# A change to a kernel

A Trainium2 kernel in Tile. Each change is traced through the code before it is run; then its result is given, and at the end why.

## The inputs

From the reference program:

~~~python
kernel_name = 'mk_conv_preact_d4_conv_nchw128_4a3cc7'
~~~

The reference program's inputs, by name, type and shape:

~~~text
x: float32 [8, 128, 64, 64]
L0_conv_conv_w: float32 [64, 64, 3, 3]
L0_conv_conv_b: float32 [64]
L0_conv_expand_w: float32 [64, 128]
L0_conv_concat_w: float32 [128, 64]
L0_conv_concat_b: float32 [64]
L0_conv_ln_g: float32 [64]
L0_conv_ln_b: float32 [64]
L0_conv_in_w: float32 [64, 256]
L0_conv_in_b: float32 [256]
L0_conv_conv1d_w: float32 [3, 128]
L0_conv_conv1d_b: float32 [128]
L0_conv_xproj_w: float32 [128, 36]
L0_conv_dt_w: float32 [4, 128]
L0_conv_dt_b: float32 [128]
L0_conv_A_log: float32 [128, 16]
L0_conv_D_ssm: float32 [128]
L0_conv_out_w: float32 [128, 64]
L0_conv_out_b: float32 [64]
L1_conv_w_down: float32 [128, 128, 9]
L1_conv_w_up: float32 [128, 128, 9]
L1_conv_w_right: float32 [128, 128, 9]
L1_conv_w_left: float32 [128, 128, 9]
L2_conv_w1: float32 [128, 128, 5, 1]
L2_conv_w3: float32 [128, 1, 3, 1]
L2_conv_w4: float32 [128, 3, 1, 8]
L3_conv_offset_w: float32 [27, 128, 3, 3]
L3_conv_offset_b: float32 [27]
L3_conv_dcn_w: float32 [128, 128, 3, 3]
L3_conv_dcn_b: float32 [128]
L3_conv_gamma: float32 [128]
L3_conv_beta: float32 [128]
~~~

## The kernel

This version passes the check below. Parts that the changes do not touch are left out, as marked.

~~~python
from contextlib import ExitStack
import numpy as np
import concourse.bass as bass
import concourse.tile as tile
from concourse import mybir
from concourse._compat import with_exitstack
from concourse.masks import make_identity
F32 = mybir.dt.float32
I32 = mybir.dt.int32
AF = mybir.ActivationFunctionType
ALU = mybir.AluOpType
PSUM = bass.MemoryType.PSUM
DRAM = bass.MemoryType.DRAM
P = 128
B, C, H, W = 8, 128, 64, 64
HW = H * W
NB2 = B // 2
GC, D, DI, N, R, KC = 64, 64, 128, 16, 4, 3
T = 512
TR = T // W
NCH = HW // T
KK = 9
SIDE = H + 3
NT = HW // P
@with_exitstack
def conv_preact_kernel(ctx: ExitStack, tc: tile.TileContext, a: dict, out: bass.AP):
    nc = tc.nc
    x_in = a["x"].rearrange("b c h w -> b c (h w)")
    y_out = out.rearrange("b c h w -> b c (h w)")
    const = ctx.enter_context(tc.tile_pool(name="const", bufs=1))
    small = ctx.enter_context(tc.tile_pool(name="small", bufs=2))
    dram = ctx.enter_context(tc.tile_pool(name="dram", bufs=1, space=DRAM))
    ident = const.tile([P, P], F32, name="ident")
    make_identity(nc, ident)
    gmat = const.tile([P, P], F32, name="gmat")
    nc.gpsimd.memset(gmat, 0.25)
    gview = gmat.rearrange("p (g q) -> p g q", q=4)
    nc.gpsimd.affine_select(
        out=gview, in_=gview, pattern=[[-4, 32], [0, 4]], compare_op=ALU.is_ge,
        fill=0.0, base=0, channel_multiplier=1,
    )
    nc.gpsimd.affine_select(
        out=gview, in_=gview, pattern=[[4, 32], [0, 4]], compare_op=ALU.is_ge,
        fill=0.0, base=3, channel_multiplier=-1,
    )
    eps = const.tile([P, 1], F32, name="eps")
    nc.gpsimd.memset(eps, 1e-5)
    x1d = [dram.tile([C, HW], F32, name=f"x1d{b}") for b in range(B)]
    x3d = [dram.tile([C, HW], F32, name=f"x3d{b}") for b in range(B)]
    tables = [dram.tile([SIDE * SIDE, 4 * C], F32, name=f"table{b}") for b in range(B)]
    def group_stats(src, psum, tag):
        st = small.tile([P, 8, 6], F32, name="gn_st")
        for i in range(8):
            nc.vector.bn_stats(st[:, i, :], src[:, i * 512 : (i + 1) * 512])
        mv = small.tile([P, 2], F32, name="gn_mv")
        nc.vector.bn_aggr(mv, st.rearrange("p a s -> p (a s)"))
        ps = psum.tile([P, 512], F32, tag=tag, name="gn_ps")
        nc.tensor.matmul(ps[:, 0:1], lhsT=gmat, rhs=mv[:, 0:1], start=True, stop=True)
        gm = small.tile([P, 1], F32, name="gn_mean")
        nc.vector.tensor_copy(gm, ps[:, 0:1])
        dm = small.tile([P, 1], F32, name="gn_dm")
        nc.vector.tensor_sub(dm, mv[:, 0:1], gm)
        vv = small.tile([P, 1], F32, name="gn_vv")
        nc.vector.scalar_tensor_tensor(vv, dm, dm, mv[:, 1:2], ALU.mult, ALU.add)
        nc.tensor.matmul(ps[:, 1:2], lhsT=gmat, rhs=vv, start=True, stop=True)
        sd = small.tile([P, 1], F32, name="gn_sd")
        nc.scalar.activation(sd, ps[:, 1:2], AF.Sqrt, bias=eps)
        rs = small.tile([P, 1], F32, name="gn_rs")
        nc.vector.reciprocal(rs, sd)
        return gm, rs
    def rows(ap):
        return ap.rearrange("p (r w) -> p r w", w=W)
    norm1 = const.tile([P, B, 2], F32, name="norm1")
    layer0(tc, a, ident, gmat, x_in, x1d, norm1)
    big = ctx.enter_context(tc.tile_pool(name="big", bufs=1))
    X = [big.tile([P, NB2, HW], F32, name=f"X{i}") for i in range(2)]
    def slot(b):
        return X[b // NB2][:, b % NB2, :]
    for b in range(B):
        nc.sync.dma_start(slot(b), x1d[b])
        nc.vector.tensor_scalar(
            slot(b), slot(b), norm1[:, b, 0:1], norm1[:, b, 1:2], ALU.subtract, ALU.mult
        )
    layer1(tc, a, X)
    layer2_and_samples(tc, a, ident, slot, x1d, x3d, tables, group_stats, rows)
    layer3(tc, a, ident, eps, slot, x3d, tables, y_out)
def layer0(tc, a, ident, gmat, x_in, x1d, norm1):
    nc = tc.nc
    CH = 2 * T
    CR = CH // W
    NCK = HW // CH
# ... lines 92 to 100 stand in the diff
            for sl, src in parts:
                nc.sync.dma_start(t[sl], src)
            return t
        ALL, LO, HI = slice(0, P), slice(0, 64), slice(64, P)
        both = lambda src: ((LO, src), (HI, src))
        expand_t = load("expand_t", [P, D], (ALL, a["expand_t"]))
        concat_w = load("concat_w", [P, D], (ALL, a["concat_w"]))
        in_w = load("in_w", [P, 2 * DI], *both(a["in_w"]))
        xproj_w = load("xproj_w", [DI, R + 2 * N], (ALL, a["xproj_w"]))
        xdt_t = load("xdt_t", [R, DI], (slice(0, R), a["xdt_t"]))
        dt_w = load("dt_w", [R, DI], (slice(0, R), a["dt_w"]))
        concat_b = load("concat_b", [P, 1], *both(a["concat_b"]))
        ln_g = load("ln_g", [P, 1], *both(a["ln_g"]))
        ln_b = load("ln_b", [P, 1], *both(a["ln_b"]))
        in_b = load("in_b", [DI, 2], (ALL, a["in_b"]))
        c1_w = load("c1_w", [DI, KC], (ALL, a["conv1d_w"]))
        c1_rows = load("c1_rows", [P, KC * DI], (ALL, a["conv1d_rows"].to_broadcast([P, KC * DI])))
        c1_b = load("c1_b", [DI, 1], (ALL, a["conv1d_b"]))
        dt_b = load("dt_b", [DI, 1], (ALL, a["dt_b"]))
        d_ssm = load("d_ssm", [DI, 1], (ALL, a["D_ssm"]))
        a_neg = load("a_neg", [DI, N], (ALL, a["A_log"]))
# ... lines 122 to 135 stand in the diff
                return pg.tile([P, T], F32, tag="g", name=name)
            avg = wp.tile([P, P], F32, name="avg")
            nc.gpsimd.memset(avg, 0.0)
            nc.gpsimd.memset(avg[LO, 0:D], 1.0 / D)
            nc.gpsimd.memset(avg[HI, D:P], 1.0 / D)
            ps = ps_g("ps_ec")
            nc.tensor.matmul(ps[LO, 0:D], lhsT=expand_t, rhs=concat_w, start=True, stop=True)
            ec = wp.tile([D, D], F32, name="ec")
            nc.vector.tensor_copy(ec, ps[LO, 0:D])
            row = wp.tile([D, 1], F32, name="row")
            nc.vector.reduce_sum(row, ec, axis=mybir.AxisListType.X)
            nc.vector.tensor_scalar_mul(row, row, -1.0 / D)
            ecc = wp.tile([D, D], F32, name="ecc")
            nc.vector.tensor_scalar_add(ecc, ec, row)
            ps = ps_g("ps_cb")
            nc.tensor.matmul(ps[:, 0:1], lhsT=avg, rhs=concat_b, start=True, stop=True)
            cbc = wp.tile([P, 1], F32, name="cbc")
            nc.vector.tensor_sub(cbc, concat_b, ps[:, 0:1])
            ps = ps_g("ps_ib")
            for i in range(2):
                nc.tensor.matmul(
                    ps[:, i : i + 1], lhsT=in_w[LO, i * DI : (i + 1) * DI], rhs=ln_b[LO], start=True, stop=True
                )
            nc.vector.tensor_add(in_b, in_b, ps[:, 0:2])
            nc.vector.tensor_scalar_mul(in_w, in_w, ln_g)
            w_k = wp.tile([P, KC, DI], F32, name="w_k")
            nc.vector.tensor_mul(
                w_k, c1_rows.rearrange("p (k i) -> p k i", i=DI), in_w[:, 0:DI].unsqueeze(1).to_broadcast([P, KC, DI])
            )
            b_xc = wp.tile([DI, KC], F32, name="b_xc")
            nc.vector.tensor_copy(b_xc[:, 0:1], c1_w[:, 2:3])
            for i in (1, 2):
                nc.vector.tensor_add(b_xc[:, i : i + 1], b_xc[:, i - 1 : i], c1_w[:, 2 - i : 3 - i])
            nc.vector.tensor_scalar(b_xc, b_xc, in_b[:, 0:1], c1_b, ALU.mult, ALU.add)
            ps = ps_g("ps_dt")
            nc.tensor.matmul(ps[:, 0:DI], lhsT=xdt_t, rhs=dt_w, start=True, stop=True)
            w_dt = wp.tile([DI, DI], F32, name="w_dt")
            nc.vector.tensor_copy(w_dt, ps[:, 0:DI])
            w_bc = wp.tile([DI, 2, 8, N], F32, name="w_bc")
            for i in range(2):
                nc.vector.tensor_copy(
                    w_bc[:, i], xproj_w[:, R + i * N : R + (i + 1) * N].unsqueeze(1).to_broadcast([DI, 8, N])
                )
            nc.scalar.activation(a_neg, a_neg, AF.Exp)
            nc.vector.tensor_scalar_mul(a_neg, a_neg, -1.0)
            quad = wp.tile([P, 32], F32, name="quad")
            nc.vector.tensor_copy(quad, ident[:, 0:32])
            for j in range(1, 4):
                nc.vector.tensor_add(quad, quad, ident[:, 32 * j : 32 * j + 32])
            m_u = wp.tile([P, 4, 8, N], F32, name="m_u")
            nc.vector.tensor_copy(
                m_u, quad.rearrange("p (r d) -> p r d", d=8).unsqueeze(3).to_broadcast([P, 4, 8, N])
            )
            m_dt = wp.tile([P, 4, 8, N], F32, name="m_dt")
            nc.vector.tensor_mul(
                m_dt, m_u, a_neg.unsqueeze(1).unsqueeze(1).to_broadcast([P, 4, 8, N])
            )
            m_y = wp.tile([P, 4, 32], F32, name="m_y")
            nc.gpsimd.memset(m_y, 1.0)
            nc.gpsimd.affine_select(
                out=m_y, in_=m_y, pattern=[[128, 4], [-16, 32]], compare_op=ALU.is_ge,
                fill=0.0, base=0, channel_multiplier=1,
            )
            nc.gpsimd.affine_select(
# ... lines 200 to 222 stand in the diff
                st = w2.tile([P, 8, 6], F32, name="st0")
                def part(i):
                    xs = w2.tile([P, T], F32, name="x_st")
                    nc.sync.dma_start(xs, x_in[b][:, i * T : (i + 1) * T])
                    at_next = lambda: nc.vector.bn_stats(st[:, i, :], xs)
                    return at_next
                def done():
                    mv = w2.tile([P, 2], F32, name="mv0")
# ... lines 231 to 243 stand in the diff
                t0 = 16 * c
                s = S[c] = {}
                lo, hi = max(0, r0 - 1), min(H, r0 + CR + 1)
                first = lo - (r0 - 1)
                n_rows = hi - lo
                def load_x():
                    s["xr"] = w2.tile([P, CR + 2, W], F32, name="xr", bufs=4)
                    nc.sync.dma_start(
                        s["xr"][:, first : first + n_rows, :], x_in[b].rearrange("p (r w) -> p r w", w=W)[:, lo:hi, :]
                    )
                def normalize():
                    gm, rs = norm0[b]
                    s["xn"] = w2.tile([P, CR + 2, W], F32, name="xn", bufs=4)
                    sl = slice(first, first + n_rows)
                    nc.vector.tensor_scalar(s["xn"][:, sl, :], s["xr"][:, sl, :], gm, rs, ALU.subtract, ALU.mult)
# ... lines 259 to 278 stand in the diff
                        nc.gpsimd.memset(q[LO, 0 : KC - 1], 0.0)
                    nc.gpsimd.tensor_mul(q[:, KC - 1 :], s["tc"], s["sq"])
                def t_edge():
                    q = s["q"]
# ... lines 283 to 352 stand in the diff
                def y_mul(h):
                    y = s["y", h]
                    nc.gpsimd.tensor_mul(y, y, s["zs"][:, h])
# ... lines 356 to 364 stand in the diff
                            q0 = r0 + 8 * h
# ... lines 366 to 385 stand in the diff
                    res = res.rearrange("p h t -> p (h t)")
                    nc.gpsimd.tensor_add(res, res, xr)
                    nc.sync.dma_start(x1d[b][:, g * CH : (g + 1) * CH], res)
                def out_stats():
                    if g == 0:
                        s["st"] = w2.tile([P, 8, 6], F32, name="st1")
                    else:
# ... lines 393 to 450 stand in the diff
                if r == 0 and j0 == 0:
                    s["carry", h] = w2.tile([P, 4, 4], F32, name="carry")
                nc.vector.tensor_mul(
                    st["bc"], st["bc"], s["bc", h][:, 0].unsqueeze(1).to_broadcast([P, 2, T])
                )
                hb = st["hb"] = w2.tile([P, 2, T], F32, name="hb", bufs=5)
                for j in (0, 1):
                    if h:
                        start = s["carry", 0][:, r, j0 + j : j0 + j + 1]
                    elif c % NCK:
                        start = S[c - 1]["carry", 1][:, r, j0 + j : j0 + j + 1]
                    else:
                        start = 0.0
                    nc.vector.tensor_tensor_scan(
                        hb[:, j, :], st["da"][:, j, :], st["bc"][:, j, :], start, ALU.mult, ALU.add
                    )
            def step_carry(i):
                c, h, r, j0 = where(i)
                nc.scalar.copy(S[c]["carry", h][:, r, j0 : j0 + 2], steps[i]["hb"][:, :, T - 1])
            def step_weigh(i):
                c, h, r, j0 = where(i)
                hb = steps[i]["hb"]
                nc.gpsimd.tensor_mul(hb, hb, S[c]["bc", h][:, 1].unsqueeze(1).to_broadcast([P, 2, T]))
            def round_sum(i):
                c, h, r, _ = where(i)
                if r == 0:
                    S[c]["ps_y", h] = py.tile([DI, T], F32, name="ps_y")
                for j in range(4):
                    nc.tensor.matmul(
                        S[c]["ps_y", h][32 * j : 32 * j + 32, :],
                        lhsT=m_y[:, r, :],
                        rhs=steps[i + j // 2]["hb"][:, j % 2, :],
                        start=(r == 0), stop=(r == 3),
                    )
            n_steps = 16 * total
# ... lines 486 to 499 stand in the diff
                    step_weigh(i - 1)
                for what in events.pop(i, ()):
# ... lines 502 to 507 stand in the diff
    with ExitStack() as ctx:
        wp = ctx.enter_context(tc.tile_pool(name="l1w", bufs=1))
        pp = ctx.enter_context(tc.tile_pool(name="l1ps", bufs=2, space=PSUM))
        for name in ("w_down", "w_up", "w_right", "w_left"):
            w = wp.tile([P, K, P], F32, name=name)
            nc.sync.dma_start(w, a[name])
            if name in ("w_down", "w_up"):
                views = [v.rearrange("p b (h w) -> p b h w", w=W) for v in X]
            else:
                views = [v.rearrange("p b (h w) -> p b w h", w=W) for v in X]
            reverse = name in ("w_up", "w_left")
            for s in range(1, H):
                cur = H - 1 - s if reverse else s
                prev = cur + 1 if reverse else cur - 1
                for i, v in enumerate(views):
                    ps = pp.tile([P, NB2, W], F32, tag=f"ps{i}", name=f"ps{i}")
                    for k in [PAD] + [k for k in range(K) if k != PAD]:
                        c0, c1 = max(0, PAD - k), min(W, W + PAD - k)
                        nc.tensor.matmul(
                            ps[:, :, c0:c1],
                            lhsT=w[:, k, :],
                            rhs=v[:, :, prev, c0 + k - PAD : c1 + k - PAD],
                            start=(k == PAD),
                            stop=(k == K - 1),
                        )
                    nc.vector.scalar_tensor_tensor(
                        v[:, :, cur, :], ps, 0.0, v[:, :, cur, :], ALU.max, ALU.add
                    )
def layer2_and_samples(tc, a, ident, slot, x1d, x3d, tables, group_stats, rows):
    nc = tc.nc
    with ExitStack() as ctx:
        wp = ctx.enter_context(tc.tile_pool(name="l2w", bufs=1))
        w2 = ctx.enter_context(tc.tile_pool(name="l2", bufs=2))
        pp = ctx.enter_context(tc.tile_pool(name="l2ps", bufs=4, space=PSUM))
        po = ctx.enter_context(tc.tile_pool(name="l2om", bufs=1, space=PSUM))
        w1 = wp.tile([P, 5, P], F32, name="w1")
        nc.sync.dma_start(w1, a["w1"])
        w3 = wp.tile([P, 3], F32, name="w3")
        nc.sync.dma_start(w3, a["w3"])
        w4s = wp.tile([P, 3, 8], F32, name="w4s")
        nc.sync.dma_start(w4s, a["w4"])
        w4 = wp.tile([P, 3, P], F32, name="w4")
        for k in range(3):
            nc.vector.tensor_copy(
                w4[:, k, :].rearrange("p (i g) -> p i g", g=8),
                w4s[:, k, :].unsqueeze(1).to_broadcast([P, 16, 8]),
            )
        offw = wp.tile([P, KK, 3 * KK], F32, name="offw")
        nc.sync.dma_start(offw, a["offset_w"])
        offb = wp.tile([3 * KK, 1], F32, name="offb")
        nc.sync.dma_start(offb, a["offset_b"])
        base_i = wp.tile([P, NT, 3, 3, 2], I32, name="base_i")
        for half in range(2):
            sl = slice(half * 64, half * 64 + 64)
            nc.gpsimd.iota(
                base_i[sl, :, :, :, 0], pattern=[[2, NT], [1, 3], [0, 3]],
                base=half - 1, channel_multiplier=0,
            )
            nc.gpsimd.iota(
                base_i[sl, :, :, :, 1], pattern=[[0, NT], [0, 3], [1, 3]],
                base=-1, channel_multiplier=1,
            )
        base = wp.tile([P, NT, 2 * KK], F32, name="base")
        nc.vector.tensor_copy(base, base_i.rearrange("p t i j c -> p t (i j c)"))
        zero = wp.tile([SIDE, 2, C], F32, name="zero")
        nc.gpsimd.memset(zero, 0.0)
        for b in range(B):
            tab = tables[b].rearrange("(y x) (q c) -> x y q c", x=SIDE, c=C)
            for q in range(4):
                gone = []
                for d in (q // 2, q % 2):
                    gone.append([(0, 2 - d), (2 - d + H, SIDE)])
# ... lines 580 to 587 left out
        t1 = wp.tile([P, H + 2, W], F32, name="t1")
        nc.gpsimd.memset(t1, 0.0)
        for b in range(B):
# ... lines 591 to 597 left out
            gm, rs = group_stats(xb, pp, "ps")
            xf = w2.tile([P, HW], F32, tag="xn", name="xn2", bufs=1)
            nc.vector.tensor_scalar(xf, xb, gm, rs, ALU.subtract, ALU.mult)
            xn = rows(xf)
            for g in range(NCH):
                r0 = g * TR
                ps = pp.tile([P, TR, W], F32, tag="ps", name="ps_t1")
                for k in (2, 0, 1, 3, 4):
                    o0, o1 = max(0, 2 - k - r0), min(TR, H + 2 - k - r0)
                    i0 = r0 + k - 2
                    nc.tensor.matmul(
                        ps[:, o0:o1, :],
                        lhsT=w1[:, k, :],
                        rhs=xn[:, i0 + o0 : i0 + o1, :],
# ... lines 612 to 614 left out
                nc.scalar.copy(t1[:, 1 + r0 : 1 + r0 + TR, :], ps)
            for g in range(NCH):
                r0 = g * TR
                t3 = w2.tile([P, TR, W], F32, name="t3")
                nc.vector.tensor_scalar_mul(t3, t1[:, r0 : r0 + TR, :], w3[:, 0:1])
                for k in (1, 2):
                    nc.vector.scalar_tensor_tensor(
                        t3, t1[:, r0 + k : r0 + k + TR, :], w3[:, k : k + 1], t3,
                        ALU.mult, ALU.add,
                    )
                ps = pp.tile([P, TR, W], F32, tag="ps", name="ps_t4")
                for k in (1, 0, 2):
                    dx = 2 * (k - 1)
                    c0, c1 = max(0, -dx), min(W, W - dx)
                    nc.tensor.matmul(
                        ps[:, :, c0:c1],
                        lhsT=w4[:, k, :],
                        rhs=xn[:, r0 : r0 + TR, c0 + dx : c1 + dx],
# ... lines 633 to 639 left out
            gm, rs = group_stats(xb, pp, "ps")
            xf = w2.tile([P, HW], F32, tag="xn", name="xn3", bufs=1)
            nc.vector.tensor_scalar(xf, xb, gm, rs, ALU.subtract, ALU.mult)
            xn = rows(xf)
            tab = tables[b].rearrange("(y x) (q c) -> x y q c", x=SIDE, c=C)
            for t0 in range(0, NT, 4):
                ps = pp.tile([P, 4, P], F32, tag="ps", name="ps_tok")
# ... lines 647 to 650 left out
                nc.scalar.copy(tok, ps)
                for q in range(4):
                    dy, dx = q // 2, q % 2
                    for r in range(2):
                        y0 = 2 * t0 + r + 2 - dy
                        nc.sync.dma_start(
                            tab[2 - dx : 2 - dx + W, y0 : y0 + 7 : 2, q, :],
                            tok[r * W : (r + 1) * W, :, :],
                        )
            om = w2.tile([P, NT, 3 * KK], F32, name="om", bufs=1)
            om_ps = [po.tile([P, NT // 2, 3 * KK], F32, tag=f"om{i}", name=f"om{i}") for i in range(2)]
            for g in range(NCH):
                r0 = g * TR
                ps = pp.tile([P, TR, W], F32, tag="ps", name="ps_off")[0 : 3 * KK]
                for k in [4] + [k for k in range(KK) if k != 4]:
                    dy, dx = k // 3 - 1, k % 3 - 1
                    o0, o1 = max(0, -(r0 + dy)), min(TR, H - r0 - dy)
                    c0, c1 = max(0, -dx), min(W, W - dx)
                    nc.tensor.matmul(
                        ps[:, o0:o1, c0:c1],
                        lhsT=offw[:, k, :],
                        rhs=xn[:, r0 + dy + o0 : r0 + dy + o1, c0 + dx : c1 + dx],
# ... lines 673 to 676 left out
                nc.scalar.activation(omc, ps.rearrange("p r w -> p (r w)"), AF.Identity, bias=offb)
# ... lines 678 to 684 left out
            for i, ps in enumerate(om_ps):
                nc.vector.tensor_copy(om[:, i * (NT // 2) : (i + 1) * (NT // 2), :], ps)
            pos = w2.tile([P, NT, 2 * KK], F32, name="pos", bufs=1)
            nc.vector.tensor_add(pos, om[:, :, 0 : 2 * KK], base)
            nc.vector.tensor_scalar(pos, pos, -2.0, float(H), ALU.max, ALU.min)
            fi = w2.tile([P, NT, 2 * KK], I32, name="fi", bufs=1)
            nc.vector.tensor_copy(fi, pos)
            fl = w2.tile([P, NT, 2 * KK], F32, name="fl", bufs=1)
            nc.vector.tensor_copy(fl, fi)
            up = w2.tile([P, NT, 2 * KK], F32, name="up", bufs=1)
# ... lines 695 to 699 left out
            nc.vector.tensor_scalar(w_lo, w_hi, -1.0, 1.0, ALU.mult, ALU.add)
# ... lines 701 to 705 left out
            lin = w2.tile([P, NT, KK], F32, name="lin", bufs=1)
            nc.vector.scalar_tensor_tensor(lin, fy, float(SIDE), fx, ALU.mult, ALU.add)
            nc.vector.tensor_scalar_add(idx, lin, float(2 * SIDE + 2))
            mask = w2.tile([P, NT, KK], F32, name="mask", bufs=1)
            nc.scalar.activation(mask, om[:, :, 2 * KK :], AF.Sigmoid)
            for dy, wy in enumerate((yx(w_lo)[0], yx(w_hi)[0])):
                mw = w2.tile([P, NT, KK], F32, name="mw", bufs=1)
                nc.vector.tensor_mul(mw, mask, wy)
                for dx, wx in enumerate((yx(w_lo)[1], yx(w_hi)[1])):
# ... lines 715 to 720 left out
def layer3(tc, a, ident, eps, slot, x3d, tables, y_out):
# ... lines 722 to 724 left out
    with ExitStack() as ctx:
        wp = ctx.enter_context(tc.tile_pool(name="l3w", bufs=1))
# ... lines 727 to 732 left out
        st = wp.tile([P, B * NCH, 6], F32, name="bn_st")
        with tc.tile_pool(name="l3m", bufs=1) as mp, tc.tile_pool(name="l3", bufs=2) as w2, tc.tile_pool(
            name="l3ps", bufs=2, space=PSUM
        ) as pp, tc.tile_pool(name="l3pr", bufs=1, space=PSUM) as pr_pool:
# ... lines 737 to 739 left out
            def begin(b):
# ... lines 741 to 744 left out
                nc.scalar.copy(wgt, wgt0)
                views[b] = idx, wgt
            def sample(b, t, k0, wps, samp, col):
                idx, _ = views[b]
                got = w2.tile([P, G3, 4, C], F32, name="got", bufs=7)
# ... lines 750 to 771 left out
                nc.scalar.copy(samp[:, k0 : k0 + G3, col : col + P], ps)
            def convolve(b, t0, samp):
                ps = pp.tile([P, PAIR * P], F32, name="ps_o")
# ... lines 775 to 778 left out
                nc.scalar.activation(
                    slot(b)[:, t0 * P : (t0 + PAIR) * P], ps, AF.Identity, bias=dcn_b
                )
            with tc.manual_schedule():
# ... lines 783 to 785 left out
                for b in range(B):
                    _, wgt = views[b]
                    for t0 in range(0, NT, PAIR):
                        if t0 == NT // 2 and b + 1 < B:
                            begin(b + 1)
                        if t0 % WT == 0:
                            wps = pp.tile([P, WT, KK, 4], F32, name="wps")
                            nc.scalar.copy(wps, wgt[:, t0 : t0 + WT, :, :])
# ... lines 794 to 800 left out
                        later.setdefault(step + 1, []).append(
                            lambda b=b, t0=t0, samp=samp: convolve(b, t0, samp)
                        )
                        if (t0 + PAIR) * P % T == 0:
                            g = (t0 + PAIR) * P // T - 1
                            later.setdefault(step + 4, []).append(
                                lambda b=b, g=g: nc.vector.bn_stats(
                                    st[:, b * NCH + g, :], slot(b)[:, g * T : (g + 1) * T]
# ... lines 809 to 813 left out
        mv = wp.tile([P, 2], F32, name="bn_mv")
        nc.vector.bn_aggr(mv, st.rearrange("p a s -> p (a s)"))
        sc = wp.tile([P, 1], F32, name="bn_sc")
        nc.scalar.activation(sc, mv[:, 1:2], AF.Sqrt, bias=eps)
        nc.vector.reciprocal(sc, sc)
        nc.vector.tensor_mul(sc, sc, gamma)
        with tc.tile_pool(name="l3e", bufs=4) as ep:
            E = 2 * T
            for b in range(B):
                for g in range(HW // E):
# ... lines 824 to 827 left out
                    nc.vector.tensor_scalar(v, v, mv[:, 0:1], sc, ALU.subtract, ALU.mult)
                    nc.scalar.activation(v, v, AF.Identity, bias=beta)
# ... lines 830 to 832 left out
def layouts(i):
    col = lambda v: v.reshape(-1, 1)
    return {
        "x": i["x"],
        "conv_w": i["L0_conv_conv_w"].transpose(1, 2, 3, 0).reshape(GC, 9, GC),
        "conv_b": col(i["L0_conv_conv_b"]),
        "expand_t": i["L0_conv_expand_w"].transpose(1, 0),
        "concat_w": i["L0_conv_concat_w"],
        "concat_b": col(i["L0_conv_concat_b"]),
        "ln_g": col(i["L0_conv_ln_g"]),
        "ln_b": col(i["L0_conv_ln_b"]),
        "in_w": i["L0_conv_in_w"],
        "in_b": i["L0_conv_in_b"].reshape(2, DI).transpose(1, 0),
# ... lines 846 to 851 left out
        "dt_b": col(i["L0_conv_dt_b"]),
        "A_log": i["L0_conv_A_log"],
        "D_ssm": col(i["L0_conv_D_ssm"]),
        "out_w": i["L0_conv_out_w"],
        "out_b": col(i["L0_conv_out_b"]),
# ... lines 857 to 870 left out
def kernel(**inputs):
# ... lines 872 to 874 left out
    arrays, args = {}, {}
    for name, v in layouts({k: np.asarray(v) for k, v in inputs.items()}).items():
        v = np.ascontiguousarray(v)
        arrays[f"in_{name}"] = v
        args[name] = nc.dram_tensor(f"in_{name}", v.shape, mybir.dt.from_np(v.dtype), kind="ExternalInput").ap()
    out = nc.dram_tensor("out", (B, C, H, W), F32, kind="ExternalOutput").ap()
    with tile.TileContext(nc) as tc:
        conv_preact_kernel(tc, args, out)
    return _run(nc, [arrays], core_ids=[0]).results[0]["out"]
~~~

## The check

Each version is built for the chip and then run in the instruction-level simulator with its race detector on. The run must end, and the outputs must be finite and agree with the reference within bounds. A version can fail by a data race, a semaphore race, a deadlock, NaN or inf, wrong values, a read of memory that it has not written, or a refusal by the build. The simulator fills memory that was never written with NaN and refuses most reads of bytes that still belong to an earlier tile. Tile gives a tile its slot at its first write; tiles of one tag take their slots in the order in which the code first writes them, while other ready work may be reordered; a deadlock over slots is found when the kernel is built.

## Change 1, to the kernel above

~~~diff
--- before.py
+++ after.py
@@ -92,9 +92,9 @@
     with ExitStack() as ctx:
         wp = ctx.enter_context(tc.tile_pool(name="l0w", bufs=1))
         w2 = ctx.enter_context(tc.tile_pool(name="l0", bufs=2))
-        pbc = ctx.enter_context(tc.tile_pool(name="l0bc", bufs=2, space=PSUM))
+        pu = ctx.enter_context(tc.tile_pool(name="l0u", bufs=2, space=PSUM))
+        pdt = ctx.enter_context(tc.tile_pool(name="l0dt", bufs=1, space=PSUM))
         py = ctx.enter_context(tc.tile_pool(name="l0y", bufs=1, space=PSUM))
-        pcv = ctx.enter_context(tc.tile_pool(name="l0cv", bufs=2, space=PSUM))
         pg = ctx.enter_context(tc.tile_pool(name="l0g", bufs=1, space=PSUM))
         def load(name, shape, *parts):
             t = wp.tile(shape, F32, name=name)
@@ -122,14 +122,10 @@
         conv = load("conv", [P, 9, GC], (HI, a["conv_w"]))
         out_w = load("out_w", [DI, D], (ALL, a["out_w"]))
         out_b = load("out_b", [P, 1], *both(a["out_b"]))
-        bias = [
-            load("bias0", [P, 1], (HI, a["conv_b"])),
-            load("bias1", [P, 1], (LO, a["conv_b"])),
-        ]
+        conv_b = load("conv_b", [P, 1], *both(a["conv_b"]))
         with tc.manual_schedule():
-            nc.scalar.preload_act_table_set("natural_log_exp_and_others")
-            nc.vector.tensor_add(bias[0][LO], out_b[LO], concat_b[LO])
-            nc.vector.tensor_add(bias[1][HI], out_b[HI], concat_b[HI])
+            nc.scalar.preload_act_table_set("exp_and_others")
+            nc.vector.tensor_add(out_b, out_b, concat_b)
             eps = wp.tile([P, 1], F32, name="eps0")
             nc.gpsimd.memset(eps, 1e-5)
             def ps_g(name):
@@ -200,23 +196,33 @@
                 out=m_y, in_=m_y, pattern=[[-128, 4], [16, 32]], compare_op=ALU.is_ge,
                 fill=0.0, base=15, channel_multiplier=-1,
             )
-            def norms(mv, gm, rs, name):
+            def norm_product(mv, gm, name):
                 ps = ps_g("ps_gn")
                 nc.tensor.matmul(ps[:, 0:1], lhsT=gmat, rhs=mv[:, 0:1], start=True, stop=True)
                 nc.vector.tensor_copy(gm, ps[:, 0:1])
-                dm = w2.tile([P, 2], F32, name=f"{name}_dm")
+                dm = w2.tile([P, 3], F32, name=f"{name}_dm")
                 nc.vector.tensor_sub(dm[:, 0:1], mv[:, 0:1], gm)
                 nc.vector.scalar_tensor_tensor(
                     dm[:, 1:2], dm[:, 0:1], dm[:, 0:1], mv[:, 1:2], ALU.mult, ALU.add
                 )
                 ps = ps_g("ps_gv")
                 nc.tensor.matmul(ps[:, 0:1], lhsT=gmat, rhs=dm[:, 1:2], start=True, stop=True)
-                nc.scalar.activation(dm[:, 0:1], ps[:, 0:1], AF.Ln, bias=eps)
-                nc.scalar.activation(rs, dm[:, 0:1], AF.Exp, scale=-0.5)
+                nc.vector.tensor_copy(dm[:, 2:3], ps[:, 0:1])
+                return dm[:, 2:3]
             total = B * NCK
             norm0 = {}
             S = {}
             events = {}
+            variances = []
+            def logs(halves):
+                for e, ln in halves:
+                    nc.scalar.activation(ln, e, AF.Ln, bias=1.0)
+                for v, _ in variances:
+                    nc.scalar.activation(v, v, AF.Ln, bias=eps)
+                nc.scalar.preload_act_table_set("exp_and_others")
+                for v, rs in variances:
+                    nc.scalar.activation(rs, v, AF.Exp, scale=-0.5)
+                variances.clear()
             def at(when, what):
                 events.setdefault(when, []).append(what)
             def plan_stats(b, t0):
@@ -231,13 +237,13 @@
                     nc.vector.bn_aggr(mv, st.rearrange("p a s -> p (a s)"))
                     gm = w2.tile([P, 1], F32, name="gm0")
                     rs = w2.tile([P, 1], F32, name="rs0")
-                    norms(mv, gm, rs, "n0")
+                    variances.append((norm_product(mv, gm, "n0"), rs))
                     norm0[b] = gm, rs
                 for i in range(8):
                     box = {}
                     at(t0 + 2 * i, lambda i=i, box=box: box.update(f=part(i)))
                     at(t0 + 2 * i + 3, lambda box=box: box["f"]())
-                at(t0 + 19, done)
+                at(t0 + 20, done)
             def plan_chunk(c):
                 b, g = c // NCK, c % NCK
                 r0 = g * CR
@@ -259,20 +265,18 @@
                 def half_x(h, rows=LO):
                     return s["xn"][rows, 1 + 8 * h : 9 + 8 * h, :].rearrange("p r w -> p (r w)")
                 def t_product():
-                    s["ps_t"] = ps_g("ps_t")
+                    ps = ps_g("ps_t")
                     for h, sl in enumerate((LO, HI)):
-                        nc.tensor.matmul(s["ps_t"][sl, :], lhsT=ecc, rhs=half_x(h), start=True, stop=True)
-                def t_square():
+                        nc.tensor.matmul(ps[sl, :], lhsT=ecc, rhs=half_x(h), start=True, stop=True)
                     s["tc"] = w2.tile([P, T], F32, name="tcen")
                     s["sq"] = w2.tile([P, T], F32, name="sq")
-                    nc.scalar.activation(s["sq"], s["ps_t"], AF.Square, bias=cbc)
-                    nc.scalar.activation(s["tc"], s["ps_t"], AF.Identity, bias=cbc)
+                    nc.scalar.activation(s["sq"], ps, AF.Square, bias=cbc)
+                    nc.scalar.activation(s["tc"], ps, AF.Identity, bias=cbc)
                 def t_var():
-                    s["ps_v"] = ps_g("ps_var")
-                    nc.tensor.matmul(s["ps_v"], lhsT=avg, rhs=s["sq"], start=True, stop=True)
-                def t_rs():
-                    nc.scalar.activation(s["sq"], s["ps_v"], AF.Ln, bias=eps)
-                    nc.scalar.activation(s["sq"], s["sq"], AF.Exp, scale=-0.5)
+                    ps = ps_g("ps_var")
+                    nc.tensor.matmul(ps, lhsT=avg, rhs=s["sq"], start=True, stop=True)
+                    nc.scalar.copy(s["sq"], ps)
+                    variances.append((s["sq"], s["sq"]))
                 def t_norm():
                     q = s["q"] = w2.tile([P, KC - 1 + T], F32, name="q")
                     if g == 0:
@@ -283,70 +287,63 @@
                     if g:
                         nc.scalar.copy(q[LO, 0 : KC - 1], S[c - 1]["q"][HI, T:])
                     nc.scalar.copy(q[HI, 0 : KC - 1], q[LO, T:])
-                def xs_product():
-                    q = s["q"]
-                    s["ps_x"] = [pcv.tile([P, T], F32, tag="cv", name="ps_x") for _ in range(2)]
+                def xs_product(h):
+                    q, sl = s["q"], (LO, HI)[h]
+                    if h == 0:
+                        s["xz"] = w2.tile([DI, 4, T], F32, name="xz", bufs=1)
+                    ps = ps_g("ps_x")
                     for k in range(KC):
-                        for h, sl in enumerate((LO, HI)):
-                            nc.tensor.matmul(
-                                s["ps_x"][h], lhsT=w_k[sl, k, :], rhs=q[sl, k : k + T],
-                                start=(k == 0), stop=(k == KC - 1),
-                            )
-                def z_product():
-                    q = s["q"]
-                    s["ps_z"] = [pcv.tile([P, T], F32, tag="cv", name="ps_z") for _ in range(2)]
-                    for h, sl in enumerate((LO, HI)):
                         nc.tensor.matmul(
-                            s["ps_z"][h], lhsT=in_w[sl, DI:], rhs=q[sl, KC - 1 :], start=True, stop=True
+                            ps, lhsT=w_k[sl, k, :], rhs=q[sl, k : k + T], start=(k == 0), stop=(k == KC - 1)
                         )
-                def xs_silu():
-                    xc = s["xc"] = w2.tile([DI, 2, T], F32, name="xc", bufs=3)
-                    for h in range(2):
-                        ps = s["ps_x"][h]
-                        edge = KC - 1 if g == 0 and h == 0 else 0
-                        nc.scalar.activation(xc[:, h, edge:], ps[:, edge:], AF.Silu, bias=b_xc[:, 2:3])
-                        for i in range(edge):
-                            nc.scalar.activation(
-                                xc[:, h, i : i + 1], ps[:, i : i + 1], AF.Silu, bias=b_xc[:, i : i + 1]
-                            )
-                def z_silu():
-                    zs = s["zs"] = w2.tile([DI, 2, T], F32, name="zs", bufs=3)
-                    for h in range(2):
-                        nc.scalar.activation(zs[:, h], s["ps_z"][h], AF.Silu, bias=in_b[:, 1:2])
-                    nc.scalar.preload_act_table_set("natural_log_exp_and_others")
+                    edge = KC - 1 if g == 0 and h == 0 else 0
+                    x = s["xz"][:, h]
+                    nc.scalar.activation(x[:, edge:], ps[:, edge:], AF.Identity, bias=b_xc[:, 2:3])
+                    for i in range(edge):
+                        nc.scalar.activation(x[:, i : i + 1], ps[:, i : i + 1], AF.Identity, bias=b_xc[:, i : i + 1])
+                def z_product(h):
+                    q, sl = s["q"], (LO, HI)[h]
+                    ps = ps_g("ps_z")
+                    nc.tensor.matmul(ps, lhsT=in_w[sl, DI:], rhs=q[sl, KC - 1 :], start=True, stop=True)
+                    nc.scalar.activation(s["xz"][:, 2 + h], ps, AF.Identity, bias=in_b[:, 1:2])
+                def silu():
+                    act = w2.tile([DI, 4, T], F32, name="act", bufs=3)
+                    nc.scalar.activation(act, s["xz"], AF.Silu)
+                    nc.scalar.preload_act_table_set("exp_and_others")
+                    s["xc"], s["zs"] = act[:, 0:2], act[:, 2:4]
                 def v_product(h):
-                    s["ps_dt"] = ps_g("ps_v")
-                    nc.tensor.matmul(s["ps_dt"], lhsT=w_dt, rhs=s["xc"][:, h], start=True, stop=True)
-                def v_exp(h):
-                    e = s["e", h] = w2.tile([DI, T], F32, name="e")
-                    rv = s["rv", h] = w2.tile([DI, T], F32, name="rv")
-                    ln = s["ln", h] = w2.tile([DI, T], F32, name="ln")
-                    nc.scalar.activation(e, s["ps_dt"], AF.Abs, bias=dt_b)
-                    nc.scalar.activation(rv, s["ps_dt"], AF.Relu, bias=dt_b)
-                    nc.scalar.activation(e, e, AF.Exp, scale=-1.0)
-                    nc.scalar.activation(ln, e, AF.Ln, bias=1.0)
-                def v_round(h):
-                    w = s["w", h] = w2.tile([DI, T], F32, name="w")
-                    nc.vector.tensor_scalar(w, s["e", h], 1.0, 1.0, ALU.add, ALU.subtract)
+                    if h == 0:
+                        s["e"] = w2.tile([DI, 2, T], F32, name="e", bufs=1)
+                        s["rv"] = w2.tile([DI, 2, T], F32, name="rv", bufs=1)
+                    ps = ps_g("ps_v")
+                    nc.tensor.matmul(ps, lhsT=w_dt, rhs=s["xc"][:, h], start=True, stop=True)
+                    nc.scalar.activation(s["e"][:, h], ps, AF.Abs, bias=dt_b)
+                    nc.scalar.activation(s["rv"][:, h], ps, AF.Relu, bias=dt_b)
+                def v_exp():
+                    nc.scalar.activation(s["e"], s["e"], AF.Exp, scale=-1.0)
+                def v_log():
+                    s["ln"] = w2.tile([DI, 2, T], F32, name="ln", bufs=1)
+                    logs([(s["e"], s["ln"])])
+                def v_round():
+                    s["w"] = w2.tile([DI, 2, T], F32, name="w", bufs=1)
+                    nc.vector.tensor_scalar(s["w"], s["e"], 1.0, 1.0, ALU.add, ALU.subtract)
                 def v_sum(h):
                     if h == 0:
                         s["dt"] = w2.tile([DI, 2, T], F32, name="dt")
                         s["u"] = w2.tile([DI, 2, T], F32, name="u")
-                    e, w = s["e", h], s["w", h]
-                    nc.gpsimd.tensor_sub(w, e, w)
-                    nc.gpsimd.tensor_add(w, w, s["ln", h])
-                    nc.gpsimd.tensor_add(s["dt"][:, h], w, s["rv", h])
-                    nc.gpsimd.tensor_mul(s["u"][:, h], s["dt"][:, h], s["xc"][:, h])
+                    w, dt = s["w"][:, h], s["dt"][:, h]
+                    nc.gpsimd.tensor_sub(w, s["e"][:, h], w)
+                    nc.gpsimd.tensor_add(w, w, s["ln"][:, h])
+                    nc.gpsimd.tensor_add(dt, w, s["rv"][:, h])
+                    nc.gpsimd.tensor_mul(s["u"][:, h], dt, s["xc"][:, h])
                 def bc_product(i, h):
-                    s["ps_bc"] = ps_g("ps_bc")
-                    nc.tensor.matmul(
-                        s["ps_bc"], lhsT=w_bc[:, i].rearrange("p d n -> p (d n)"), rhs=s["xc"][:, h],
-                        start=True, stop=True,
-                    )
-                def bc_copy(i, h):
                     if i == 0:
                         s["bc", h] = w2.tile([P, 2, T], F32, name="bc", bufs=3)
-                    nc.scalar.copy(s["bc", h][:, i], s["ps_bc"])
+                    ps = ps_g("ps_bc")
+                    nc.tensor.matmul(
+                        ps, lhsT=w_bc[:, i].rearrange("p d n -> p (d n)"), rhs=s["xc"][:, h], start=True, stop=True
+                    )
+                    nc.scalar.copy(s["bc", h][:, i], ps)
                 def y_gate(h):
                     y = s["y", h] = w2.tile([DI, T], F32, name="y", bufs=3)
                     nc.vector.scalar_tensor_tensor(y, s["xc"][:, h], d_ssm, s["ps_y", h], ALU.mult, ALU.add)
@@ -356,9 +353,8 @@
                 taps = [4] + [k for k in range(9) if k != 4]
                 def conv_taps(ks):
                     if 4 in ks:
-                        s["ps_c"] = [pcv.tile([P, T], F32, tag="cv", name="ps_c") for _ in range(2)]
-                        for h, sl in enumerate((LO, HI)):
-                            nc.tensor.matmul(s["ps_c"][h][sl], lhsT=ec, rhs=half_x(h), start=True, stop=False)
+                        s["ps_c"] = ps_g("ps_c")
+                        s["res"] = w2.tile([P, 2, T], F32, name="res")
                     for k in ks:
                         dy, dx = k // 3 - 1, k % 3 - 1
                         for h, sl in enumerate((HI, LO)):
@@ -366,20 +362,24 @@
                             o0, o1 = max(0, -(q0 + dy)), min(TR, H - q0 - dy)
                             c0, c1 = max(0, -dx), min(W, W - dx)
                             nc.tensor.matmul(
-                                s["ps_c"][h].rearrange("p (r w) -> p r w", w=W)[sl, o0:o1, c0:c1],
+                                s["ps_c"].rearrange("p (r w) -> p r w", w=W)[sl, o0:o1, c0:c1],
                                 lhsT=conv[HI, k, :],
                                 rhs=s["xn"][HI, 1 + 8 * h + o0 + dy : 1 + 8 * h + o1 + dy, c0 + dx : c1 + dx],
                                 start=(k == 4), stop=(k == taps[-1]),
                             )
+                    if taps[-1] in ks:
+                        for h, sl in enumerate((HI, LO)):
+                            nc.scalar.activation(
+                                s["res"][HI, h], s["ps_c"][sl], AF.Relu, bias=conv_b[sl]
+                            )
                 def y_product():
+                    ps = ps_g("ps_o")
                     for h, sl in enumerate((LO, HI)):
-                        nc.tensor.matmul(s["ps_c"][h][sl], lhsT=out_w, rhs=s["y", h], start=False, stop=True)
-                def out_relu():
-                    res = s["res"] = w2.tile([P, 2, T], F32, name="res")
-                    ps = s["ps_c"]
-                    nc.scalar.activation(res[:, 0], ps[0], AF.Relu, bias=bias[0])
-                    nc.scalar.activation(res[HI, 1], ps[1][LO], AF.Relu, bias=bias[1][LO])
-                    nc.scalar.activation(res[LO, 1], ps[1][HI], AF.Relu, bias=bias[1][HI])
+                        nc.tensor.matmul(ps[sl], lhsT=ec, rhs=half_x(h), start=True, stop=False)
+                    for h, sl in enumerate((LO, HI)):
+                        nc.tensor.matmul(ps[sl], lhsT=out_w, rhs=s["y", h], start=False, stop=True)
+                    for h, sl in enumerate((LO, HI)):
+                        nc.scalar.activation(s["res"][LO, h], ps[sl], AF.Relu, bias=out_b[sl])
                 def out_add():
                     res = s["res"]
                     xr = s["xr"][:, 1 : 1 + CR, :].rearrange("p r w -> p (r w)")
@@ -393,58 +393,62 @@
                         s["st"] = S[c - 1]["st"]
                     for h in range(2):
                         nc.vector.bn_stats(s["st"][:, 2 * g + h, :], s["res"][:, h])
-                    if g == NCK - 1:
-                        mv = w2.tile([P, 2], F32, name="mv1")
-                        nc.vector.bn_aggr(mv, s["st"].rearrange("p a s -> p (a s)"))
-                        norms(mv, norm1[:, b, 0:1], norm1[:, b, 1:2], "n1")
+                def out_norm():
+                    mv = w2.tile([P, 2], F32, name="mv1")
+                    nc.vector.bn_aggr(mv, s["st"].rearrange("p a s -> p (a s)"))
+                    variances.append((norm_product(mv, norm1[:, b, 0:1], "n1"), norm1[:, b, 1:2]))
+                def also(f, *args):
+                    return lambda: f(*args)
                 at(t0 - 33, load_x)
-                at(t0 - 29, normalize)
-                at(t0 - 26, t_product)
-                at(t0 - 25, t_square)
+                at(t0 - 27, normalize)
+                at(t0 - 25, t_product)
                 at(t0 - 24, t_var)
-                at(t0 - 23, t_rs)
-                at(t0 - 22, t_norm)
-                at(t0 - 20, t_edge)
-                at(t0 - 15, xs_product)
-                at(t0 - 14, xs_silu)
-                at(t0 - 14, z_product)
-                at(t0 - 14, z_silu)
+                if c == 0:
+                    at(t0 - 23, also(logs, []))
+                at(t0 - 21, t_norm)
+                at(t0 - 19, t_edge)
                 for h in range(2):
-                    at(t0 - 12 + h, lambda h=h: v_product(h))
-                    at(t0 - 11 + h, lambda h=h: v_exp(h))
-                    at(t0 - 10 + h, lambda h=h: v_round(h))
-                    at(t0 - 9 + 2 * h, lambda h=h: v_sum(h))
-                for i, h in ((0, 0), (1, 0), (0, 1), (1, 1)):
-                    when = t0 - 5 + 2 * h + i
-                    at(when, lambda i=i, h=h: bc_product(i, h))
-                    at(when + 1, lambda i=i, h=h: bc_copy(i, h))
-                for h in range(2):
-                    at(t0 + 8 * h + 10, lambda h=h: y_gate(h))
-                    at(t0 + 8 * h + 11, lambda h=h: y_mul(h))
-                for i, ks in enumerate((taps[0:1], taps[1:3], taps[3:5], taps[5:7], taps[7:9])):
-                    at(t0 + 22 + i, lambda ks=ks: conv_taps(ks))
-                at(t0 + 26, y_product)
-                at(t0 + 27, out_relu)
-                at(t0 + 28, out_add)
-                at(t0 + 33, out_stats)
+                    at(t0 - 16 + h, also(xs_product, h))
+                    at(t0 - 14 + h, also(z_product, h))
+                    at(t0 - 11 + h, also(v_product, h))
+                    at(t0 - 6 + 2 * h, also(v_sum, h))
+                    for i in range(2):
+                        at(t0 - 6 + 2 * h + i, also(bc_product, i, h))
+                    at(t0 + 10 + 8 * h, also(y_gate, h))
+                    at(t0 + 11 + 8 * h, also(y_mul, h))
+                at(t0 - 13, silu)
+                at(t0 - 10, v_exp)
+                at(t0 - 9, v_round)
+                at(t0 - 7, v_log)
+                at(t0 + 14, also(conv_taps, taps[0:5]))
+                at(t0 + 15, also(conv_taps, taps[5:9]))
+                at(t0 + 25, y_product)
+                at(t0 + 26, out_add)
+                at(t0 + 30, out_stats)
+                if g == NCK - 1:
+                    at(t0 + 36, out_norm)
             def where(i):
                 return i // 16, i // 8 % 2, i // 2 % 4, 2 * (i % 2)
             steps = {}
-            def spread(i, mask, src):
+            def spread(i, ps, mask, src):
                 c, h, r, j0 = where(i)
                 for j in (0, 1):
                     q = slice(32 * (j0 + j), 32 * (j0 + j) + 32)
                     nc.tensor.matmul(
-                        steps[i]["bc"][:, j, :],
+                        ps[:, j, :],
                         lhsT=mask[q, r].rearrange("p d n -> p (d n)"),
                         rhs=S[c][src][q, h, :],
                         start=True, stop=True,
                     )
+            def step_u(i):
+                steps[i]["bc"] = pu.tile([P, 2, T], F32, name="u_ps")
+                spread(i, steps[i]["bc"], m_u, "u")
+            def step_dt(i):
+                steps[i] = {"dt": pdt.tile([P, 2, T], F32, name="dt_ps")}
+                spread(i, steps[i]["dt"], m_dt, "dt")
             def step_decay(i):
-                steps[i] = {"bc": pbc.tile([P, 2, T], F32, name="bc_ps")}
-                spread(i, m_dt, "dt")
-                da = steps[i]["da"] = w2.tile([P, 2, T], F32, name="da")
-                nc.scalar.activation(da, steps[i]["bc"], AF.Exp)
+                da = steps[i]["da"] = w2.tile([P, 2, T], F32, name="da", bufs=3)
+                nc.scalar.activation(da, steps[i]["dt"], AF.Exp)
             def step_scan(i):
                 c, h, r, j0 = where(i)
                 s, st = S[c], steps[i]
@@ -486,14 +490,16 @@
             for c in range(total):
                 plan_chunk(c)
                 if c % NCK == 0:
-                    plan_stats(c // NCK, 16 * c - 57)
-            for i in range(min(events), n_steps + 40):
+                    plan_stats(c // NCK, 16 * c - 64)
+            for i in range(min(events), n_steps + 60):
                 if 0 <= i + 1 < n_steps:
-                    step_decay(i + 1)
+                    step_u(i + 1)
+                if 0 <= i + 2 < n_steps:
+                    step_dt(i + 2)
                 if 0 <= i - 1 < n_steps:
                     step_carry(i - 1)
-                if 0 <= i + 1 < n_steps:
-                    spread(i + 1, m_u, "u")
+                if 0 <= i + 2 < n_steps:
+                    step_decay(i + 2)
                 if 0 <= i < n_steps:
                     step_scan(i)
                 if 0 <= i - 1 < n_steps:
@@ -502,6 +508,7 @@
                     what()
                 if i % 2 and 0 <= i - 3 < n_steps:
                     round_sum(i - 3)
+            logs([])
 def layer1(tc, a, X):
     nc = tc.nc
     K, PAD = 9, 4
~~~

### Trace

1. The hunks, in order.
- Pools: `pbc` and `pcv` go; `pu` (2 bufs) and `pdt` (1 buf) come, both PSUM, tiles [P,2,T].
- Biases: `bias[0/1]` become `conv_b` on both halves; `out_b += concat_b`; the preload names `exp_and_others`.
- `norms` becomes `norm_product`, returning `dm[:, 2:3]`; Ln and Exp move into `logs`, fed by `variances`; `done` moves to t0+20.
- `t_product` and `t_var` merge with their readers; `sq` is queued in `variances`.
- The xs, z, v and bc products each take tag "g" and are evacuated at once; new SBUF tiles `xz`, `act`, `e`, `rv`, `ln`, `w`.
- `conv_taps` writes one `ps_c` in tag "g" and fills `res[HI]`; `y_product` fills `res[LO]`.
- `out_norm` is split off; all event times change.
- `step_u`, `step_dt`, `step_decay` are split; `da` gets 3 bufs.
- `plan_stats` starts at 16c-64; the loop is longer; a final `logs([])`.

2. PSUM banks. `pu` 2×2, `pdt` 2, `py` 1, `pg` 1: 8 of 8. Before: 4+1+2+1 = 8.

3. SBUF of `l0`, KiB per partition. CH=1024, CR=16, so `xr` is 18×64×4 B = 4.5.
- Common: x_st 4, xr 18, xn 18, tcen 4, sq 4, q 4, dt 8, u 8, bc 12, y 6, res 8, hb 20 = 114.
- Old only: xc 12, zs 12, e/rv/ln/w 16, da 8 = 48.
- New: xz 8, act 24, e/rv/ln/w 16, da 12 = 60.
- 174, plus about 17 in `l0w` and about 1.5 in const: about 192. `big` opens after `layer0`. The Trainium skill page "SBUF — State Buffer" gives about 208 usable, so 16 remain.

4. Who writes `rs0` before `normalize` reads it? Only `logs`.
- b=0: stats start at -64, `done` at -44, `normalize` of chunk 0 at -27.
- `logs` calls: `at(t0 - 23, also(logs, []))` for c=0 at -23, then `v_log` at 16c-7: -7, 9, 25, and so on.
- Between -44 and -27 there is no `logs` call. The earliest is -23.
- The variance for b=0 is appended at -44 and sits in the list. At -27 `tensor_scalar(s["xn"]..., gm, rs, ...)` reads `rs` from `norm0[b]`. `gm` was written in `norm_product`; `rs` was created by `w2.tile([P, 1], F32, name="rs0")` and not yet written.
- The loop starts at `min(events)` = -64 and pops events in rising i, so the order traced is `done` (-44), `load_x` (-33), `normalize` (-27), `t_product` (-25), `t_var` (-24), `logs` (-23).
- Does `norm_product` write `rs`? Its signature is `(mv, gm, name)`; it does not receive it. The printed `done` continues with `norm0[b] = gm, rs` and nothing else. The diff shows hunk lines 231 to 243 whole, so nothing is hidden there.
- The first read of `rs0` precedes its first write in program order, on every schedule.

5. Could an earlier `logs` exist? The search for calls gives three: inside `v_log`, the `c == 0` event, and the final one. Chunk 0's `v_log` is at -7. No chunk has negative c. The write at -23 comes after the read, so the dependency tracker sees a write-after-read, not a read-after-write, and orders the read first.

6. Later batches. b=1: c=4, stats start 0, `done` at 20, `v_log` of chunk 2 at 25, `normalize` of chunk 4 at 64-27 = 37. Written at 25, read at 37. b=7: c=28, `done` at 404, `v_log` at 16×26-7 = 409, read at 421. The fault is confined to b=0, chunk 0; chunk 1 normalises at -11, after -23.

7. `sq`. `t_var` of chunk c at 16c-24; `v_log` of chunk c-1 at 16c-23; `t_norm` at 16c-21. Chunk 0 uses the extra call at -23. Every `sq` is converted before it is read.

8. `dm` slots, 2 bufs per name. `n0_dm` is consumed within 21 steps, next one 64 later. `out_norm` for c=3 at 84, `logs` at 89. Last: c=31 at 532, below 512+60; the final `logs([])` writes `norm1[:, 7, 1:2]`.

9. Tag "g", one slot, held across events only by `ps_c` (16c+14 to 16c+15). Other users mod 16: `xs_product` 0,1; `z_product` 2,3; `v_product` 5,6; `t_product` 7; `t_var` 8; `y_product` 9; `bc_product` 10 to 13; `done` 16c-44 ≡ 4; `out_norm` ≡ 4. Nothing at 14 or 15 besides the taps, so no slot cycle.

10. Same-tick order. `z_product(1)` is registered for t0-13 inside the loop, before `silu`, so `xz[:, 3]` is written first. `v_product(1)` at t0-10 precedes `v_exp`. `v_round` at -9 and `v_log` at -7 read `e`; `v_sum` at -6 and -4 follow. `step_dt(i+2)` for the chunk's first step runs at t0-2, for h=1 at t0+6; both after `v_sum`.

11. Accumulation. `ps_c`: tap 4 with `start` on HI and LO, different quadrants, full rows and columns. The Trainium skill page "PSUM — Partial Sum Buffer" says groups in different quadrants of a bank are independent. All taps use `conv[HI]` and `xn[HI]`, one row tile. In `y_product`, `ec` takes rows 0-63 and `out_w` rows 0-127, start then stop per half. `spread` puts j=0 and j=1 in separate banks.

12. Partition shifts. `res[HI, 0]` from `ps_c[HI]`, `res[HI, 1]` from `ps_c[LO]` with `conv_b[LO]`; `res[LO, 1]` from `ps[HI]` with `out_b[HI]`. Bias and input share partitions, both halves loaded by `both`. `res` is fully written by t0+25, read at t0+26.

13. Lifetimes. `act` is written at t0-13, last read by `y_mul(1)` at t0+19: 32 steps, third slot reused at 48. `res` written t0+14, last read t0+30; two slots, reuse at t0+46. `xn` from t0-27 to t0+25, 52 steps under 64. `steps[i]` is made at i-2 by `step_dt`, `bc` added at i-1; for i=0 the loop passes -2 and -1. `u_ps` for i+1 reuses the slot of i-1, released by scan i-1.

14. Table loads. `Ln` and `Silu` lose their preload; the Trainium skill page "ScalarE: Activation LUTs" states that the back end places a load before any activation needing one. How the builder treats this under `manual_schedule` is not printed.

15. Weighing. Space, banks, slots and accumulation close. Step 4 stands on every schedule: `normalize` of chunk 0 at -27 reads `rs0` before `logs` at -23 writes it. The tile has no slot before its first write, so the builder could refuse the read, which the printed lines do not settle; a NaN fill would surface as NaN. The fault itself is a read of memory never written, and that is the forecast.

Verdict before the run: it reads memory that it has not written, or goes out of bounds (chance of passing: 3 in 100).

### Result

The version read memory that it had not written, or went out of bounds.

~~~text
RuntimeError: Attempt to read data for sbuf tensor rs0_255 (id: 62) accessed memory that's uninitialized
~~~

## Trying a fix

Step 4 found this fault: `rs0_255` is batch 0's `rs0`, read by `normalize` of chunk 0 at -27 while the first `logs` call stands at -23. A repair must convert batch 0's queued variance after `done` at -44 and before -27.

~~~diff
--- before.py
+++ after.py
@@ -405,4 +405,5 @@
                 at(t0 - 24, t_var)
                 if c == 0:
+                    at(t0 - 28, also(logs, []))
                     at(t0 - 23, also(logs, []))
                 at(t0 - 21, t_norm)
~~~

At -28 `logs` finds exactly batch 0's pair, writes `rs0` and clears the list; the call at -23 still converts chunk 0's `sq`. No tile, bank or byte is added, and later batches are converted by `v_log` before their `normalize`. The slot and bank counts of the other tiles close on recount. What remains is a fault hidden behind the early stop, perhaps in the table loads or in a left-out line. Chance of passing: 88 in 100.

The patched version passed the check.

The run confirms that with `at(t0 - 28, also(logs, []))` chunk 0 reads a written `rs0`, and that no second fault lay behind the stop; the patched version was not run on a chip. The patch cures the fault. It keeps the whole change and adds, once, a `logs` call with its table preload on the scalar engine. Any step from -43 to -28 would serve as well.

## Why change 1 failed

The rule comes from the code: the only writer of `rs0` is `nc.scalar.activation(rs, v, AF.Exp, scale=-0.5)` in `logs`, so a `logs` call must fall between `done` and the batch's first `normalize`. Before the change, `norms` wrote `rs` inside `done`, at -57+19 = -38, ahead of `normalize` at -29.

A chip would be harmed too (not run): by the code, chunk 0 of batch 0 would be scaled by leftover SBUF bytes.

The trace in hindsight. Step 4 decided it, and step 6 rightly confined the fault to batch 0, chunk 0.

Step 1 is false in part: not all event times change, since `load_x` (t0-33), `t_var` (t0-24), `y_gate` (t0+10+8h) and `y_mul` (t0+11+8h) keep theirs, and `e`, `rv`, `ln` and `w` are reshaped, not new. Step 14 is false in part: "`Ln` and `Silu` lose their preload". Only `Ln` does; the old preloads both named `natural_log_exp_and_others`, and no printed preload served `Silu`. Step 13 is off by one step for `res`: the tile is named at t0+14 but first written at t0+15, after the last taps, so its slot is reused at t0+47. The lifetimes still close.

Step 5's claim that the read is ordered first rested on builder behaviour; the message bears it out. The result settles step 15's doubt: the build accepted the early read and the simulator refused it, rather than giving NaN. The patched version, one added line away, settles for the simulator step 14's doubt on table loads.

To carry over. When a change defers a write into a queue that later events flush, list the flush times and check that one lies between each enqueue and the first read. Check the first trip on its own, since no earlier trip flushes for it.
